# A change to a kernel

A Trainium2 kernel in raw Bass. Each change is traced through the code before it is run; then its result is given, and at the end why.

## The inputs

From the reference program:

~~~python
kernel_name = 'mk_conv_preact_d2_conv_nchw96_8468e6'
~~~

The reference program's inputs, by name, type and shape:

~~~text
x: float32 [4, 96, 256, 256]
L0_conv_Wq: float32 [96, 96]
L0_conv_bq: float32 [96]
L0_conv_Wk: float32 [96, 96]
L0_conv_bk: float32 [96]
L0_conv_Wv: float32 [96, 96]
L0_conv_bv: float32 [96]
L0_conv_Wp: float32 [96, 96]
L0_conv_bp: float32 [96]
L0_conv_lepe_w: float32 [96, 1, 3, 3]
L0_conv_lepe_b: float32 [96]
L1_conv_in_proj_w: float32 [192, 96]
L1_conv_conv_w: float32 [96, 1, 3, 3]
L1_conv_conv_b: float32 [96]
L1_conv_x_proj_w: float32 [2, 8, 96]
L1_conv_dt_proj_w: float32 [2, 96, 6]
L1_conv_dt_proj_b: float32 [2, 96]
L1_conv_A_logs: float32 [192, 1]
L1_conv_Ds: float32 [192]
L1_conv_out_norm_w: float32 [96]
L1_conv_out_norm_b: float32 [96]
L1_conv_out_proj_w: float32 [96, 96]
L1_conv_scale_w: float32 [1, 96, 1, 1]
~~~

## The kernel

This version passes the check below. Parts that the changes do not touch are left out, as marked.

~~~python
from contextlib import ExitStack, contextmanager
import numpy as np
import concourse.bass as bass
from concourse import mybir
F32 = mybir.dt.float32
U32 = mybir.dt.uint32
ALU = mybir.AluOpType
ACT = mybir.ActivationFunctionType
AX = mybir.AxisListType
B, C, H, W = 4, 96, 256, 256
GS = 8
P = GS * GS
GH, GW = H // GS, W // GS
NW = B * GH * GW
# ... lines 15 to 19 left out
R = 6
# ... lines 21 to 23 left out
def unit_constants():
# ... lines 25 to 36 left out
    group = np.kron(np.eye(C // 3), np.ones((3, 3))).astype(np.float32) / np.float32(3)
# ... lines 38 to 42 left out
class Core:
# ... lines 44 to 47 left out
    def sb(self, name, shape, dt=F32):
        return self.ctx.enter_context(self.nc.sbuf_tensor(name, shape, dt))
# ... lines 50 to 54 left out
    def apart(self, eng):
        eng.sem_inc(self.passed, 1)
# ... lines 57 to 63 left out
def setup_weights(core, w):
    nc, d = core.nc, core.d
    with core.stage() as k:
# ... lines 67 to 85 left out
        loads = [
# ... lines 87 to 90 left out
            (w["wd"][C:C + 1, :, :], d["dtb"]), (w["inw"][:], d["in_w_t"]), (w["wo"][:], d["wo_t"]),
# ... lines 92 to 94 left out
        with nc.Block() as block:
            @block.sync
            def _(sp):
                for to, src in loads:
                    sp.dma_start(to, src).then_inc(loaded, 16)
# ... lines 100 to 103 left out
            def _(dve):
                dve.wait_ge(loaded, 16 * len(loads))
                nc.vector.tensor_tensor(bsum[:], bvl[:, 0:1], bvl[:, 1:2], ALU.add).then_inc(summed, 1)
                nc.vector.tensor_tensor(w["dsum"][:], ds[:, 0:1], ds[:, 1:2], ALU.add)
# ... lines 108 to 117 left out
                nc.vector.tensor_tensor(crow[:], p2[0:1, 0:C], bp[:], ALU.add).then_inc(crow_ready, 1)
                dve.wait_ge(powed, 1)
                nc.vector.tensor_scalar(w["nega"][:], aexp[:], -1.0, None, ALU.mult).then_inc(stored, 1)
# ... lines 121 to 135 left out
def image_stats(core, w, stats, pooled, wconv):
# ... lines 137 to 140 left out
    with core.stage() as k:
        xin = k.sb("a_x", [C, SLOTS, RT])
        x_in = [k.sem(f"a_x_in{s}") for s in range(SLOTS)]
# ... lines 144 to 149 left out
        with nc.Block() as block:
            @block.scalar
            def _(act):
                act.sem_inc(copied, 2)
# ... lines 154 to 167 left out
            def _(pe):
                pe.sem_inc(multiplied, 2)
# ... lines 170 to 180 left out
            def _(sp):
                sp.dma_start(shifts[:], d["shifts"]).then_inc(shifts_in, 16)
                with sp.Fori(0, B) as b:
                    with sp.Fori(0, GH // SLOTS) as g:
                        for s in range(SLOTS):
                            sp.wait_ge(x_free, b * GH + g * SLOTS + (s + 1))
                            sp.dma_start(xin[:, s, :], x[:, b, g * SLOTS + s, :]).then_inc(x_in[s], 16)
            @block.vector
            def _(dve):
                dve.sem_inc(x_free, SLOTS)
                with dve.Fori(0, NT // SLOTS) as g:
                    for s in range(SLOTS):
                        dve.wait_ge(x_in[s], g * 16 + 16)
# ... lines 194 to 201 left out
def group_coefficients(core, w, name, stats, gscale, gbias):
    nc = core.nc
    with core.stage() as k:
# ... lines 205 to 210 left out
        step, grouped, rooted = k.sem(name + "step"), k.sem(name + "grouped"), k.sem(name + "rooted")
        per = NT // B * 24
        with nc.Block() as block:
            @block.vector
            def _(dve):
# ... lines 216 to 219 left out
                nc.vector.tensor_tensor(var[:], mv[:, :, 0], mv[:, :, 0], ALU.mult)
                nc.vector.tensor_copy(s2[:, 0, :], mv[:, :, 0]).then_inc(step, 1)
                dve.wait_ge(step, 2)
                nc.vector.tensor_tensor(s2[:, 1, :], var[:], mv[:, :, 1], ALU.add).then_inc(step, 1)
# ... lines 224 to 226 left out
                nc.vector.tensor_tensor(var[:], gs[:, 0, :], gs[:, 0, :], ALU.mult).then_inc(step, 1)
# ... lines 228 to 230 left out
                nc.vector.tensor_scalar(var[:], std[:], GEPS, None, ALU.add).then_inc(step, 1)
# ... lines 232 to 234 left out
                nc.vector.tensor_tensor(std[:], gscale[:], gscale[:], ALU.mult).then_inc(step, 1)
                dve.wait_ge(step, 9)
                nc.vector.scalar_tensor_tensor(mv[:, :, 0], std[:], -0.5, var[:], ALU.mult, ALU.mult).then_inc(step, 1)
                dve.wait_ge(step, 10)
                nc.vector.scalar_tensor_tensor(gscale[:], mv[:, :, 0], 1.5, gscale[:], ALU.add, ALU.mult
                                               ).then_inc(step, 1)
                dve.wait_ge(step, 11)
                nc.vector.scalar_tensor_tensor(gbias[:], gs[:, 0, :], -1.0, gscale[:], ALU.mult, ALU.mult)
# ... lines 243 to 251 left out
def top_windows(core, pooled, gscale, gbias, nbr_w, nbr_i):
    nc = core.nc
    T = NW // 128
    HALF = 1024
    with core.stage() as k:
# ... lines 257 to 266 left out
        ps = [k.ps(f"sim{i}", [128, HALF]) for i in range(4)]
        normed, own_ready, sim, copied, step, kept, exped, fin = (
            k.sem("b_" + n) for n in ("normed", "own_ready", "sim", "copied", "step", "kept", "exped", "fin"))
        Q = NW // HALF
        with nc.Block() as block:
# ... lines 272 to 280 left out
            def _(pe):
                pe.sem_inc(sim, Q)
                pe.wait_ge(normed, 1)
                with pe.Fori(0, T // 2) as i:
                    for u in range(2):
                        pe.wait_ge(own_ready, i * 2 + (u + 1))
                        for q in range(Q):
                            pe.wait_ge(copied, (i * 2 + u) * Q + q)
                            for h in range(2):
                                mm = nc.tensor.matmul(ps[q][:, h * 512:(h + 1) * 512], own[:, u, :],
                                                      pooled[:, q * HALF + h * 512:q * HALF + (h + 1) * 512],
# ... lines 292 to 294 left out
            def _(act):
                act.sem_inc(copied, Q - 1)
                act.sem_inc(kept, 2)
                with act.Fori(0, T // 2) as i:
                    for u in range(2):
                        act.wait_ge(kept, i * 2 + (u + 1))
                        for q in range(Q):
                            act.wait_ge(sim, (i * 2 + u) * Q + (q + 1 + Q))
                            nc.scalar.copy(score[:, u, q * HALF:(q + 1) * HALF], ps[q][:]).then_inc(copied, 1)
                act.wait_ge(step, 1)
                nc.scalar.activation(ex[:], diff[:], ACT.Exp).then_inc(exped, 1)
            @block.vector
            def _(dve):
                for b in range(B):
                    sl = pooled[:, b * GH * GW:(b + 1) * GH * GW]
                    last = nc.vector.tensor_scalar(sl, sl, gscale[:, b:b + 1], gbias[:, b:b + 1],
                                                   ALU.mult, ALU.add)
# ... lines 312 to 327 left out
                dve.wait_ge(exped, 1)
                nc.vector.tensor_reduce(tot[:], ex[:], AX.X, ALU.add).then_inc(step, 1)
# ... lines 330 to 332 left out
                nc.vector.tensor_tensor(nbr_w[:], ex[:], rtot[:].unsqueeze(2).to_broadcast([128, T, TOPK]), ALU.mult)
def window_convs(core, w, wconv, gscale, gbias):
# ... lines 335 to 338 left out
    Q = 8
# ... lines 340 to 344 left out
    with core.stage() as k:
# ... lines 346 to 353 left out
        x_in = [k.sem(f"l_x_in{q}") for q in range(Q)]
        part_out = [k.sem(f"l_part_out{q}") for q in range(Q)]
        xg_out = [k.sem(f"l_xg_out{s}") for s in range(NS)]
        (coef_set, xn_ready, turned, turned_dve, turned_act, conved, conved_dve, conved_act, back, back_out,
         projected, added, ones, freed) = (
            k.sem("l_" + n) for n in ("coef_set", "xn_ready", "turned", "turned_dve", "turned_act", "conved",
                                      "conved_dve", "conved_act", "back", "back_out", "projected", "added",
                                      "ones", "freed"))
# ... lines 362 to 365 left out
        with nc.Block() as block:
            @block.sync
            def _(sp):
                with sp.Fori(0, B) as b:
                    with sp.Fori(0, M) as m:
                        for q in range(Q):
                            sp.wait_ge(freed, (b * M + m) * Q + (q + 1))
                            sp.dma_start(xr[:, q, :], x[:, b, m * Q + q, :]).then_inc(x_in[q], 16)
            @block.scalar
            def _(act):
                act.sem_inc(back_out, 2)
                act.sem_inc(conved_act, 1)
                for s in range(NS):
                    act.sem_inc(xg_out[s], 16)
                with act.Fori(0, B) as b:
# ... lines 381 to 383 left out
                    with act.Fori(0, M) as m:
                        j = b * M + m
                        for q in range(Q + 1):
                            if q < Q:
                                act.wait_ge(x_in[q], j * 16 + 16)
# ... lines 389 to 405 left out
                        for g in range(TG):
                            act.wait_ge(back, j * TG + (g + 1))
                            if g == 0:
                                act.wait_ge(ones, 1)
# ... lines 410 to 413 left out
            def _(dve):
                dve.sem_inc(conved_dve, 1)
                dve.sem_inc(added, 2)
                nc.vector.memset(lc[C:C + 1, :, :], 1.0).then_inc(ones, 1)
                with dve.Fori(0, B * M) as j:
# ... lines 419 to 424 left out
                    for g in range(TG):
                        q, s = g // GPR, g % GPR
                        dve.wait_ge(projected, j * TG + (g + 1))
                        res = xr[:, q, :].rearrange("c (r n k) -> c n r k", r=GS, k=GS)[:, s * 8:(s + 1) * 8]
                        nc.vector.tensor_tensor(res, pw[g % 2][:], res, ALU.add).then_inc(added, 1)
            @block.gpsimd
            def _(pool):
                pool.sem_inc(freed, Q)
                with pool.Fori(0, B * M) as j:
                    for q in range(Q + 1):
# ... lines 435 to 438 left out
                        if q:
                            pool.wait_ge(part_out[q - 1], j * 16 + 16)
                            pool.sem_inc(freed, 1)
            @block.tensor
            def _(pe):
                def project(j, g):
                    pe.wait_ge(back_out, j * TG + (g + 3))
                    pe.wait_ge(added, j * TG + (g + 1))
                    nc.tensor.matmul(pw[g % 2][:].rearrange("c n r k -> c (n r k)"), w["wp1"][:], lc[:, g % 2, :],
                                     start=True, stop=True).then_inc(projected, 1)
                pe.wait_ge(ones, 1)
# ... lines 450 to 484 left out
def attend(core, w, stats, nbr_w, nbr_i, gscale, gbias):
    nc, d = core.nc, core.d
    UW = 16
    UT = UW * P
    N = NW // UW
    UPR = GW // UW
    SLOTS = 4
    BODY = SLOTS * UPR
# ... lines 493 to 496 left out
    assert BODY * UW == 128 and BODY == 2 * QUARTERS
# ... lines 498 to 502 left out
    with core.stage() as k:
# ... lines 504 to 509 left out
        rs = k.sb("d_rs", [128, 2, 8])
# ... lines 511 to 521 left out
        p_o = k.ps("d_p_o", [C, UW, GS, GS])
        xw_in, cx_in, pr_in, x1_out = ([k.sem(f"d_{n}{s}") for s in range(SLOTS)]
                                       for n in ("xw_in", "cx_in", "pr_in", "x1_out"))
        (ones, queries, queries_out, scores, maxed, centred, exped, softmaxed, p_ready, values, values_out,
         turned, turned_out, attended, added, x1_ready) = (
            k.sem("d_" + n) for n in ("ones", "queries", "queries_out", "scores", "maxed", "centred", "exped",
# ... lines 528 to 536 left out
        def mixes(n, i):
            return not isinstance(n, int) or 0 <= n < N - AHEAD * BODY
# ... lines 539 to 541 left out
        def units(step):
            def over(eng):
                for j in range(-2, BODY):
                    step(j, j % BODY, j // BODY, lambda m: m >= 0)
                with eng.Fori(1, T - AHEAD) as i:
                    for k in range(BODY):
                        step(i * BODY + k, k, i, lambda m: True)
                for j in range(N - AHEAD * BODY, N + 3):
                    step(j, j % BODY, j // BODY, lambda m: m < N)
            return over
        def landed(i, k):
            return (i + k // BODY) * 16 + 16
        def slot(k):
            return k % BODY // UPR
        with nc.Block() as block:
# ... lines 557 to 599 left out
            def _(pe):
                def make_queries(n, k, i):
                    if k % UPR == 0:
                        pe.wait_ge(xw_in[slot(k)], landed(i, k))
                    if k % BODY == 0:
                        pe.wait_ge(cur_set, i + k // BODY + 1)
                    wait(pe, queries_out, n)
                    for h in range(2):
                        lo = (k % UPR) * UW + h * 8
                        row = xw[:, slot(k), :].rearrange("c (r n k) -> c n r k", r=GS, k=GS)
# ... lines 610 to 612 left out
                def make_values(n, k, h):
                    wait(pe, values_out, n * 2 + h)
                    for j in range(4):
                        lo = (k % UPR) * UW + (h * 4 + j) * 2
                        mm = nc.tensor.matmul(p_v[:, j * C:(j + 1) * C],
                                              cx[0:C, slot(k), lo:lo + 2, :].rearrange("c n s -> c (n s)"),
                                              w["wvp"][:], start=True, stop=True)
                    mm.then_inc(values, 1)
                def score(n, k, i):
                    if k % UPR == 0:
                        pe.wait_ge(cx_in[slot(k)], landed(i, k))
                    pe.wait_ge(queries_out, n + 1)
                    wait(pe, centred, n - 1)
                    for v in range(UW):
                        half, col = v // 2 % 2, 2 * (v // 4) + v % 2
                        mm = nc.tensor.matmul(p_s[k % 2][half * P:(half + 1) * P, col, :],
                                              tq[:, k % 2, v * P:(v + 1) * P],
                                              cx[:, slot(k), (k % UPR) * UW + v, :], start=True, stop=True)
# ... lines 631 to 639 left out
                def apply(n, k):
# ... lines 641 to 643 left out
                    for j in range(UW // 2):
                        mm = nc.tensor.matmul(
                            p_o[:, 2 * j:2 * j + 2, :, :].rearrange("c n r k -> c (n r k)"), vt[:, k % 2, j, :],
# ... lines 647 to 662 left out
                pe.wait_ge(ones, 1)
                units(step)(pe)
            @block.scalar
            def _(act):
# ... lines 667 to 674 left out
                for s in range(2):
                    act.sem_inc(ctx_done[s], 16)
# ... lines 677 to 683 left out
                act.wait_ge(ones, 1)
                act.wait_ge(spread, 1)
                set_current(0)
                def step(n, k, i, live):
# ... lines 688 to 702 left out
                    if live(n + 1):
                        act.wait_ge(centred, n + 2)
                        e = ex[:, (k + 1) % 2, :, :]
                        nc.scalar.activation(e, e, ACT.Exp, scale=SCALE).then_inc(exped, 1)
                    if mixes(n, i) and k % 2:
                        store_ctx(i + AHEAD, k // 2)
                    if k == BODY - 3 and (not isinstance(n, int) or 0 <= n < N - BODY):
# ... lines 710 to 712 left out
            def _(dve):
                nc.vector.memset(at[:], 0.0)
                nc.vector.memset(cx[C:C + 1, :, :, :], 1.0).then_inc(ones, 1)
                for h in range(QUARTERS):
                    ins = nc.vector.tensor_scalar(every[:, :, h, :], nbr_i[:], float(QUARTERS), float(h),
                                                  ALU.mult, ALU.add)
                ins.then_inc(every_set, 1)
                dve.wait_ge(folded, 1)
                for b in range(B):
                    per = slice(b * (T // B), (b + 1) * (T // B))
                    nc.vector.tensor_copy(scales[:, per], gscale[:, b:b + 1].to_broadcast([C, T // B]))
                    ins = nc.vector.tensor_scalar(biases[:, per], p_t[:, b:b + 1].to_broadcast([C + 1, T // B]),
                                                  w["gb"][:, 0:1], None, ALU.add)
                ins.then_inc(spread, 1)
                def mix(t, h, j):
                    s, wj = h % 2, nbr_w[:, t, j:j + 1]
                    to = rows_near[:, s, 0, :]
                    if j == 0:
                        dve.wait_ge(got[s], t * (QUARTERS // 2 * 16 * TOPK) + (h // 2 + 1) * 16 * TOPK)
                        ins = nc.vector.tensor_scalar(to, to, wj, None, ALU.mult)
                    else:
                        dve.wait_ge(summed, t * (QUARTERS * TOPK) + (h * TOPK + j))
                        ins = nc.vector.scalar_tensor_tensor(to, rows_near[:, s, j, :], wj, to, ALU.mult, ALU.add)
# ... lines 736 to 740 left out
                def step(n, k, i, live):
# ... lines 742 to 751 left out
                    if live(n - 2):
                        o, q = n - 2, k - 2
                        half = q % UPR
                        if half == 0:
                            dve.wait_ge(pr_in[slot(q)], landed(i, q))
                        dve.wait_ge(attended, o + 1)
                        rows = pr[:, slot(q), :].rearrange("c (r w) -> c r w", r=GS)
                        res = rows[:, :, half * 128:half * 128 + 128].rearrange("c r (n k) -> c n r k", k=GS)
                        nc.vector.tensor_tensor(res, p_o[:], res, ALU.add).then_inc(added, 1)
                        dve.wait_ge(added, o + 1)
                        for h in range(2):
                            st = stats[:, bass.ds(o * 12 + h * 6, 6)] if not isinstance(o, int) else \
                                stats[:, o * 12 + h * 6:o * 12 + h * 6 + 6]
                            ins = nc.vector.bn_stats(st, rows[:, h * 4:h * 4 + 4, half * 128:half * 128 + 128])
# ... lines 766 to 768 left out
                    if live(m):
                        dve.wait_ge(exped, m + 1)
                        nc.vector.tensor_reduce(sm[:, s, :], ex[:, s, :, :], AX.X, ALU.add).then_inc(softmaxed, 1)
                        dve.wait_ge(softmaxed, m * 2 + 1)
                        nc.vector.reciprocal(rs[:, s, :], sm[:, s, :]).then_inc(softmaxed, 1)
                        dve.wait_ge(softmaxed, m * 2 + 2)
                        nc.vector.tensor_tensor(pn[:, s, :, :], ex[:, s, :, :],
                                                rs[:, s, :].unsqueeze(2).to_broadcast([128, 8, P]),
                                                ALU.mult).then_inc(p_ready, 1)
# ... lines 778 to 792 left out
HALF = 1024
TILE = 2 * HALF
# ... lines 795 to 799 left out
def image_units(n, body, step, start=lambda b: None, ahead=2, behind=0):
    def over(eng):
        with eng.Fori(0, B) as b:
            start(b)
            for j in range(-ahead, body):
                step(b * n + j, j % body, b, j // body, lambda o, j=j: j + o >= 0)
            with eng.Fori(1, n // body - 1) as i:
                for j in range(body):
                    step(b * n + i * body + j, j, b, i, lambda o: True)
            for j in range(n - body, n + behind):
                step(b * n + j, j % body, b, j // body, lambda o, j=j: 0 <= j + o < n)
    return over
def project_in(core, w, gscale, gbias):
    nc, d = core.nc, core.d
    x1, xc, zs = tokens(d["x1"]), tokens(d["xc"]), tokens(d["zs"])
    PER = NTILE // B
    with core.stage() as k:
# ... lines 817 to 822 left out
        px = [k.ps(f"p_px{i}", [C, HALF]) for i in range(2)]
        pz = [k.ps(f"p_pz{i}", [C, HALF]) for i in range(2)]
        x_in = [k.sem(f"p_x_in{s}") for s in range(4)]
# ... lines 826 to 828 left out
        with nc.Block() as block:
            @block.sync
            def _(sp):
                with sp.Fori(0, NTILE // 4) as i:
                    for s in range(4):
                        sp.wait_ge(made, i * 8 + (2 * s + 2))
                        sp.dma_start(xi[:, s, :], x1[:, i * 4 + s, :]).then_inc(x_in[s], 16)
            @block.tensor
            def _(pe):
                pe.sem_inc(made, 8)
# ... lines 839 to 843 left out
                with pe.Fori(0, B) as b:
                    pe.wait_ge(w_set, b + 1)
                    core.apart(pe)
                    with pe.Fori(0, PER // 4) as i:
                        for s in range(4):
                            pe.wait_ge(x_in[s], b * (PER // 4 * 16) + i * 16 + 16)
                            for h in range(2):
# ... lines 851 to 853 left out
                                for p, lo in ((px, 0), (pz, C)):
                                    for q in range(2):
                                        mm = nc.tensor.matmul(
                                            p[h][:, q * 512:(q + 1) * 512], wcur[:, lo:lo + C],
                                            xi[:, s, h * HALF + q * 512:h * HALF + (q + 1) * 512],
# ... lines 859 to 861 left out
            def _(dve):
                dve.sem_inc(xc_ready, 2)
# ... lines 864 to 867 left out
                with dve.Fori(0, B) as b:
                    dve.wait_ge(made, b * (2 * PER) + 8)
                    nc.vector.tensor_scalar(wcur[:], w["inw"][:], gscale[:, bass.ds(b, 1)], None, ALU.mult
# ... lines 871 to 876 left out
                    with dve.Fori(0, PER // 2) as i:
                        for s in range(2):
                            dve.wait_ge(xc_out[s], b * (PER // 2 * 16) + i * 16)
                            for h in range(2):
                                dve.wait_ge(made, b * (2 * PER) + i * 4 + (2 * s + h + 9))
                                nc.vector.tensor_scalar(xo[:, s, h * HALF:(h + 1) * HALF], px[h][:],
                                                        bcur[:, 0:1], None, ALU.add).then_inc(xc_ready, 1)
            @block.scalar
            def _(act):
                nc.scalar.preload_act_table(ACT.Silu)
                act.sem_inc(zs_ready, 2)
                with act.Fori(0, B) as b:
                    act.wait_ge(b_set, b + 1)
                    with act.Fori(0, PER // 2) as i:
                        for s in range(2):
                            act.wait_ge(zs_out[s], b * (PER // 2 * 16) + i * 16)
                            for h in range(2):
                                act.wait_ge(made, b * (2 * PER) + i * 4 + (2 * s + h + 9))
                                nc.scalar.activation(zo[:, s, h * HALF:(h + 1) * HALF], pz[h][:], ACT.Silu,
                                                     bias=bcur[:, 1:2]).then_inc(zs_ready, 1)
            @block.gpsimd
            def _(pool):
                with pool.Fori(0, NTILE // 2) as i:
                    for s in range(2):
                        for ready, outs, to, src in ((xc_ready, xc_out, xc, xo), (zs_ready, zs_out, zs, zo)):
                            pool.wait_ge(ready, i * 4 + (2 * s + 4))
                            core.apart(pool)
                            pool.dma_start(to[:, i * 2 + s, :], src[:, s, :]).then_inc(outs[s], 16)
# ... lines 905 to 907 left out
def image_convs(core, w):
# ... lines 909 to 916 left out
    with core.stage() as k:
# ... lines 918 to 935 left out
        x_in = [k.sem(f"v_x_in{s}") for s in range(3)]
        u_out = [k.sem(f"v_u_out{s}") for s in range(2)]
        STEPS = 6
        with nc.Block() as block:
            @block.sync
            def _(sp):
# ... lines 942 to 944 left out
                for to, src in loads:
                    sp.dma_start(to, src).then_inc(consts, 16)
                sp.wait_ge(zeroed, 1)
                with sp.Fori(0, C // STEPS) as i:
                    for j in range(STEPS):
                        sp.wait_ge(made, i * (STEPS * GROUPS) + (j + 1) * GROUPS)
                        for t in range(T):
                            sp.dma_start(xi[:, j % 3, t, :, 1:W + 1], halves[i * STEPS + j, :, t, :, :]
                                         ).then_inc(x_in[j % 3], 16)
# ... lines 954 to 964 left out
            def _(dve):
# ... lines 966 to 968 left out
                with dve.Fori(0, C // 2) as i:
                    for s in range(2):
# ... lines 971 to 973 left out
                        for dy in range(3):
                            if dy:
                                dve.wait_ge(built, (i * 2 + s) * 2 + dy)
                            for dx in range(3):
                                tap = taps[:, bass.ds(i * 18 + (s * 9 + dy * 3 + dx), 1)]
                                to = band[:, s, dx, :]
                                if dy == 0:
                                    ins = nc.vector.tensor_scalar(to, rows[:, dy, :], tap, None, ALU.mult)
                                else:
                                    ins = nc.vector.scalar_tensor_tensor(to, rows[:, dy, :], tap, to,
                                                                         ALU.mult, ALU.add)
                            ins.then_inc(banded if dy == 2 else built, 1)
                for dy in range(3):
                    if dy:
                        dve.wait_ge(seam_built, dy)
                    for g in range(NS):
                        for dx in range(3):
                            tap = seam_taps[:, g, dy * 3 + dx:dy * 3 + dx + 1]
                            to = seam_band[:, g, dx, :]
                            if dy == 0:
                                ins = nc.vector.tensor_scalar(to, seams[:, dy, :], tap, None, ALU.mult)
                            else:
                                ins = nc.vector.scalar_tensor_tensor(to, seams[:, dy, :], tap, to,
                                                                     ALU.mult, ALU.add)
                    ins.then_inc(seam_built, 1)
            @block.tensor
            def _(pe):
                pe.sem_inc(made, 3 * GROUPS)
                with pe.Fori(0, C // STEPS) as i:
                    for j in range(STEPS):
                        pe.wait_ge(banded, i * STEPS + (j + 1))
                        pe.wait_ge(x_in[j % 3], (i * 2 + (j // 3 + 1)) * (16 * T))
# ... lines 1006 to 1019 left out
                    for dx in range(3):
                        mm = nc.tensor.matmul(pc[g % (2 * GROUPS)][0:MS, 0, :], seam_band[:, g, dx, :],
                                              seam_x[:, g, dx:dx + W], start=(dx == 0), stop=(dx == 2))
                    mm.then_inc(seam_made, 1)
            @block.scalar
            def _(act):
                nc.scalar.preload_act_table(ACT.Silu)
                act.sem_inc(acted, 2 * GROUPS)
                with act.Fori(0, C // 2) as i:
                    for s in range(2):
                        act.wait_ge(freed, i * 2 + (s + 1))
                        for g in range(GROUPS):
                            act.wait_ge(made, i * (2 * GROUPS) + ((s + 3) * GROUPS + g + 1))
                            nc.scalar.activation(uo[:, s, g // 2, g % 2 * 2:g % 2 * 2 + 2, :],
                                                 pc[s * GROUPS + g][:],
                                                 ACT.Silu, bias=cbc[:, s:s + 1]).then_inc(acted, 1)
                for g in range(NS):
                    act.wait_ge(seam_made, g + 1)
                    nc.scalar.activation(seam_u[:, g, :], pc[g % (2 * GROUPS)][0:MS, 0, :], ACT.Silu,
                                         bias=seam_cb[:, g:g + 1]).then_inc(seam_acted, 1)
            @block.gpsimd
            def _(pool):
                pool.sem_inc(freed, 2)
                with pool.Fori(0, C // 2) as i:
                    for s in range(2):
                        pool.wait_ge(acted, i * (2 * GROUPS) + (s + 3) * GROUPS)
                        for t in range(T):
                            row = t * 128 + t
                            pool.dma_start(u[i * 2 + s, :, row:row + 127, :].rearrange("b p w -> p b w"),
                                           uo[t:t + 127, s, t, :, :]).then_inc(u_out[s], 16)
                        pool.wait_ge(u_out[s], i * (16 * T) + 16 * T)
                        pool.sem_inc(freed, 1)
                for s in range(2):
                    pool.wait_ge(u_out[s], C // 2 * 16 * T)
def scan_pass(core, w, way):
    nc, d = core.nc, core.d
    u, yf, y = tokens(d["u"]), tokens(d["yf"]), tokens(d["y"])
    PER = NTILE // B
    N = 2 * PER
    SLOTS = 4
    BODY = 2 * SLOTS
    DEEP = 4
    n_ = f"s{way}_"
    with core.stage() as k:
        ui = k.sb(n_ + "ui", [C + 1, SLOTS, TILE])
        fi = k.sb(n_ + "fi", [C, SLOTS, TILE]) if way else None
        yo = k.sb(n_ + "yo", [C, 2, TILE])
        ex = k.sb(n_ + "ex", [C, 2, HALF])
        dl = k.sb(n_ + "dl", [C, 2, HALF])
# ... lines 1069 to 1084 stand in the diff
            return b * (PER // SLOTS * 16) + (i + k // BODY) * 16 + 16
        def half(k, n=HALF):
            h = k % 2 if way == 0 else 1 - k % 2
            return slice(h * n, (h + 1) * n)
        def slot(k):
            return k % BODY // 2
        def place(t):
            return t if way == 0 else NTILE - 1 - t
        with nc.Block() as block:
            @block.sync
            def _(sp):
                def load(t, s):
                    sp.dma_start(ui[0:C, s, :], u[:, place(t), :]).then_inc(u_in[s], 16)
                    if way:
                        sp.dma_start(fi[:, s, :], yf[:, place(t), :]).then_inc(f_in[s], 16)
                def store(t, s):
                    sp.wait_ge(y_ready, t * 2 + 3)
                    core.apart(sp)
                    sp.dma_start((yf if way == 0 else y)[:, place(t), :], yo[:, s % 2, :]).then_inc(y_out[s % 2], 16)
                for s in range(2):
                    sp.sem_inc(y_out[s], 16)
                for s in range(SLOTS):
                    load(s, s)
                with sp.Fori(0, NTILE // SLOTS - 1) as i:
                    for s in range(SLOTS):
                        t = i * SLOTS + s
                        store(t, s)
                        load(t + SLOTS, s)
                for s in range(SLOTS):
                    store(NTILE - SLOTS + s, s)
                for s in range(2):
                    sp.wait_ge(y_out[s], NTILE // 2 * 16 + 16)
            @block.tensor
            def _(pe):
                def product(p, lhs, k, rows):
                    for q in range(2):
                        lo = half(k).start + q * 512
                        mm = nc.tensor.matmul(p[:, q * 512:(q + 1) * 512], lhs, ui[0:rows, slot(k), lo:lo + 512],
                                              start=True, stop=True)
                    return mm
                def step(m, k, b, i, live):
                    if live(0):
                        pe.wait_ge(bu, m + 1)
                        product(p_b, w["bc"][:, way, 0, :], k, C).then_inc(b_made, 1)
                    if live(3):
                        kk = k + 3
                        if kk % 2 == 0:
                            pe.wait_ge(u_in[slot(kk)], landed(b, i, kk))
# ... lines 1133 to 1142 stand in the diff
            @block.scalar
            def _(act):
                nc.scalar.preload_act_table_set("natural_log_exp_and_others")
                def step(m, k, b, i, live):
                    kk = k + 2
                    e = ex[:, (k + 3) % 2, :]
                    if live(3):
                        act.wait_ge(raw, m + 4)
                        nc.scalar.activation(e, p_d[(k + 3) % 2][:], ACT.Abs).then_inc(sized, 1)
                    if live(2):
                        act.wait_ge(delta, m + 5)
                        nc.scalar.activation(da[:, kk % DEEP, :], dl[:, kk % 2, :], ACT.Exp,
                                             scale=w["nega"][:, way:way + 1]).then_inc(decays, 1)
# ... lines 1156 to 1162 stand in the diff
                        act.wait_ge(exped, m + 4)
                        nc.scalar.activation(e, e, ACT.Ln, bias=1.0).then_inc(logged, 1)
                units(step)(act)
            @block.gpsimd
            def _(pool):
                def step(m, k, b, i, live):
                    if live(2):
                        kk = k + 2
# ... lines 1171 to 1183 stand in the diff
                dve.sem_inc(delta, 2)
                dve.sem_inc(y_ready, 1)
                dve.sem_inc(bu, 1)
                dve.sem_inc(seen, 1)
# ... lines 1188 to 1194 stand in the diff
                    if live(0):
                        d = db[:, k % DEEP, :]
                        dve.wait_ge(gained, m + 1)
                        dve.wait_ge(b_made, m + 1)
                        nc.vector.tensor_tensor(d, d, p_b[:], ALU.mult).then_inc(bu, 1)
                        dve.wait_ge(decays, m + 1)
                    if live(2):
                        kk = k % 2
                        dve.wait_ge(logged, m + 3)
                        nc.vector.scalar_tensor_tensor(dl[:, kk, :], p_d[kk][:], 0.0, ex[:, kk, :],
                                                       ALU.max, ALU.add).then_inc(delta, 1)
                    if live(0):
                        dve.wait_ge(bu, m + 2)
                        r = slice(None) if way == 0 else slice(None, None, -1)
                        before = hs[:, (k + 1) % 2, HALF - 1:HALF] if way == 0 else hs[:, (k + 1) % 2, 0:1]
                        nc.vector.tensor_tensor_scan(hs[:, k % 2, r], da[:, k % DEEP, r], db[:, k % DEEP, r], before,
                                                     ALU.mult, ALU.add).then_inc(scanned, 1)
                        dve.wait_ge(scanned, m + 1)
                        dve.wait_ge(c_made, m + 1)
                        if k % 2 == 0:
# ... lines 1215 to 1226 stand in the diff
    x1, y, zs = tokens(d["x1"]), tokens(d["y"]), tokens(d["zs"])
    out = d["out"].rearrange("b c h w -> c b (h w)").rearrange("c b (t n) -> c b t n", n=TILE)
    PER = NTILE // B
    SLOTS = 4
    BODY = 2 * SLOTS
# ... lines 1232 to 1238 stand in the diff
        p_o = k.ps("o_p_o", [C, HALF])
        y_in, x_in, z_in, out_done = ([k.sem(f"o_{n}{s}") for s in range(SLOTS)]
                                      for n in ("y_in", "x_in", "z_in", "out_done"))
        (eps_set, centred, squared, vared, logged, rooted, normed, affine, gated, projected, finished) = (
            k.sem("o_" + n) for n in ("eps_set", "centred", "squared", "vared", "logged", "rooted", "normed",
                                      "affine", "gated", "projected", "finished"))
        def landed(b, i, k):
            return b * (PER // SLOTS * 16) + (i + k // BODY) * 16 + 16
        def slot(k):
            return k % BODY // 2
        def half(k):
            return slice(k % 2 * HALF, (k % 2 + 1) * HALF)
        with nc.Block() as block:
            @block.sync
            def _(sp):
                def load(t, s):
                    sp.dma_start(yi[:, s, :], y[:, t, :]).then_inc(y_in[s], 16)
                    sp.dma_start(zi[:, s, :], zs[:, t, :]).then_inc(z_in[s], 16)
                    sp.dma_start(xi[:, s, :], x1[:, t, :]).then_inc(x_in[s], 16)
                def tiles(b, i, more):
                    for s in range(SLOTS):
                        t = b * PER + i * SLOTS + s
                        sp.wait_ge(finished, t * 2 + 3)
                        core.apart(sp)
                        sp.dma_start(out[:, b, i * SLOTS + s, :], xi[:, s, :]).then_inc(out_done[s], 16)
                        if more or s == 0:
                            last = (s - 1) % SLOTS
                            sp.wait_ge(out_done[last], b * (PER // SLOTS * 16) + i * 16 + (32 if s else 16))
                            load(t + SLOTS - 1, last)
                for s in range(SLOTS):
                    sp.sem_inc(out_done[s], 16)
                for s in range(SLOTS - 1):
                    load(s, s)
                with sp.Fori(0, B - 1) as b:
                    with sp.Fori(0, PER // SLOTS) as i:
                        tiles(b, i, True)
                with sp.Fori(0, PER // SLOTS - 1) as i:
                    tiles(B - 1, i, True)
                tiles(B - 1, PER // SLOTS - 1, False)
                for s in range(SLOTS):
# ... lines 1279 to 1285 stand in the diff
                                              start=True, stop=True)
                    mm.then_inc(done, 1)
                def step(m, k, b, i, live):
                    if live(2):
                        kk = k + 2
                        if kk % 2 == 0:
# ... lines 1292 to 1306 stand in the diff
                act.wait_ge(eps_set, 1)
                def step(m, k, b, i, live):
                    r = rs[:, (k + 1) % 2, :]
                    if live(1):
                        act.wait_ge(vared, m + 2)
                        nc.scalar.activation(r, p_v[:], ACT.Ln, bias=eps[:, 0:1]).then_inc(logged, 1)
                    if live(2):
                        act.wait_ge(centred, m + 3)
                        nc.scalar.activation(sq[:, k % 2, :], p_y[k % 2][:], ACT.Square).then_inc(squared, 1)
                    if live(1):
                        act.wait_ge(logged, m + 2)
                        nc.scalar.activation(r, r, ACT.Exp, scale=-0.5).then_inc(rooted, 1)
                image_units(N, BODY, step)(act)
            @block.vector
            def _(dve):
                dve.sem_inc(normed, 2)
# ... lines 1323 to 1332 stand in the diff
                    if live(1):
                        kk = (k + 1) % 2
                        dve.wait_ge(rooted, m + 2)
                        dve.wait_ge(gated, m + 1)
                        nc.vector.tensor_tensor(tn[:, kk, :], p_y[kk][:], rs[:, kk, :], ALU.mult).then_inc(normed, 1)
# ... lines 1338 to 1344 stand in the diff
                def step(m, k, b, i, live):
                    if live(1):
                        kk = k + 1
# ... lines 1348 to 1355 stand in the diff
    with ExitStack() as ctx:
        core = Core(nc, ctx, dram)
        w = {n: core.sb("w_" + n, s) for n, s in dict(
            ident=[128, 128], group=[C, C], centre=[C, C], mean=[C, C], g=[C, C + 1], gb=[C + 1, 1],
            wvp=[C, C], wp1=[C + 1, C], lepe=[128, C * 9], wd=[C + 1, 2, C], bc=[C, 2, 2, C],
            nega=[C, 2], dsum=[C, 1], inw=[C, 2 * C], wo=[C, C], onwb=[C, 2], scale=[C, 1]).items()}
        gscale, gbias = core.sb("gscale", [C, B]), core.sb("gbias", [C, B])
        nbr_w = core.sb("nbr_w", [128, NW // 128, TOPK])
        nbr_i = core.sb("nbr_i", [128, NW // 128, TOPK], U32)
        setup_weights(core, w)
        with ExitStack() as early:
            wconv = early.enter_context(nc.sbuf_tensor("wconv", [128, C * 128], F32))
            with ExitStack() as pool:
                stats = pool.enter_context(nc.sbuf_tensor("stats", [C, NT * 24], F32))
                pooled = pool.enter_context(nc.sbuf_tensor("pooled", [C, NW], F32))
                image_stats(core, w, stats, pooled, wconv)
                group_coefficients(core, w, "g0", stats, gscale, gbias)
                top_windows(core, pooled, gscale, gbias, nbr_w, nbr_i)
            if upto < 2:
                return
            window_convs(core, w, wconv, gscale, gbias)
        if upto < 3:
            return
        with ExitStack() as pool:
            stats = pool.enter_context(nc.sbuf_tensor("stats1", [C, NT * 24], F32))
            attend(core, w, stats, nbr_w, nbr_i, gscale, gbias)
            group_coefficients(core, w, "g1", stats, gscale, gbias)
        if upto < 4:
            return
        project_in(core, w, gscale, gbias)
        if upto < 5:
            return
        image_convs(core, w)
        if upto < 6:
            return
        scan_pass(core, w, 0)
        if upto < 7:
            return
        scan_pass(core, w, 1)
        if upto < 8:
            return
        norm_gate_out(core, w)
def declare(nc, d):
    for name, shape in dict(xg=(NW, C * P), ctx=(NW, C * P), part=(C, NT, RT), x1=(C, NT, RT), xc=(C, B * H, W),
                            u=(C, B * H, W), yf=(C, B * L), y=(C, B * L), zs=(C, B * L)).items():
        d[name] = nc.dram_tensor("mid_" + name, shape, F32, kind="Internal").ap()
def arrays(i):
    f = lambda a: np.ascontiguousarray(a)
# ... lines 1404 to 1419 left out
    out.update(seam_taps=f(np.repeat(cw.transpose(1, 0, 2), B * 4, axis=0)),
               seam_cb=f(np.repeat(cbias.T, B * 2, axis=0)))
# ... lines 1422 to 1434 left out
~~~

## The check

Each version is built for the chip and then run in the instruction-level simulator with its race detector on. The run must end, and the outputs must be finite and agree with the reference within bounds. A version can fail by a data race, a semaphore race, a deadlock, NaN or inf, wrong values, a read of memory that it has not written, or a refusal by the build. The simulator fills memory that was never written with NaN and refuses most reads of bytes that still belong to an earlier tile.

## Change 1, to the kernel above

~~~diff
--- before.py
+++ after.py
@@ -1069,16 +1069,16 @@
         da = k.sb(n_ + "da", [C, DEEP, HALF])
         db = k.sb(n_ + "db", [C, DEEP, HALF])
         hs = k.sb(n_ + "hs", [C, 2, HALF])
-        us = k.sb(n_ + "us", [C, DEEP, HALF]) if way else None
+        us = None if way else k.sb(n_ + "us", [C, DEEP, HALF])
         p_d = [k.ps(f"{n_}p_d{i}", [C, HALF]) for i in range(2)]
         p_b = k.ps(n_ + "p_b", [C, HALF])
         p_c = k.ps(n_ + "p_c", [C, HALF])
         u_in, f_in = ([k.sem(f"{n_}{n}{s}") for s in range(SLOTS)] for n in ("u_in", "f_in"))
         y_out = [k.sem(f"{n_}y_out{s}") for s in range(2)]
-        (ones, raw, b_made, c_made, sized, exped, logged, delta, decays, gained, bu, scanned, y_ready, skip, skipped,
+        (ones, raw, b_made, c_made, sized, exped, logged, delta, decays, gained, bu, scanned, y_ready, skip,
          cleared, seen) = (
             k.sem(n_ + n) for n in ("ones", "raw", "b_made", "c_made", "sized", "exped", "logged", "delta", "decays", "gained",
-                                    "bu", "scanned", "y_ready", "skip", "skipped", "cleared", "seen"))
+                                    "bu", "scanned", "y_ready", "skip", "cleared", "seen"))
         def units(step, start=lambda b: None):
             return image_units(N, BODY, step, start, ahead=3)
         def landed(b, i, k):
@@ -1133,10 +1133,7 @@
                         pe.wait_ge(delta, m + 4)
                         product(p_d[kk % 2], w["wd"][:, way, :], kk, C + 1).then_inc(raw, 1)
                     if live(0):
-                        if way:
-                            pe.wait_ge(seen, m + 1)
-                        else:
-                            pe.wait_ge(y_ready, m + 1)
+                        pe.wait_ge(seen, m + 1)
                         product(p_c, w["bc"][:, way, 1, :], k, C).then_inc(c_made, 1)
                 pe.wait_ge(ones, 1)
                 units(step)(pe)
@@ -1156,7 +1153,7 @@
                     if live(3):
                         act.wait_ge(sized, m + 4)
                         nc.scalar.activation(e, e, ACT.Exp, scale=-1.0).then_inc(exped, 1)
-                    if live(2) and way:
+                    if live(2) and way == 0:
                         nc.scalar.activation(us[:, kk % DEEP, :], ui[0:C, slot(kk), half(kk)], ACT.Identity,
                                              scale=w["dsum"][:, 0:1]).then_inc(skip, 1)
                     if live(3):
@@ -1171,13 +1168,17 @@
                         pool.wait_ge(delta, m + 5)
                         nc.gpsimd.tensor_tensor(db[:, kk % DEEP, :], dl[:, kk % 2, :], ui[0:C, slot(kk), half(kk)],
                                                 ALU.mult).then_inc(gained, 1)
-                        if way:
-                            pool.wait_ge(skip, m + 3)
-                            if kk % 2 == 0:
-                                pool.wait_ge(f_in[slot(kk)], landed(b, i, kk))
-                            us_ = us[:, kk % DEEP, :]
-                            nc.gpsimd.tensor_tensor(us_, us_, fi[:, slot(kk), half(kk)], ALU.add
-                                                    ).then_inc(skipped, 1)
+                    if live(0):
+                        pool.wait_ge(seen, m + 2)
+                        to = yo[:, k // 2 % 2, half(k)]
+                        if way == 0:
+                            pool.wait_ge(skip, m + 1)
+                            more = us[:, k % DEEP, :]
+                        else:
+                            if k % 2 == 0:
+                                pool.wait_ge(f_in[slot(k)], landed(b, i, k))
+                            more = fi[:, slot(k), half(k)]
+                        nc.gpsimd.tensor_tensor(to, to, more, ALU.add).then_inc(y_ready, 1)
                 units(step)(pool)
             @block.vector
             def _(dve):
@@ -1188,7 +1189,7 @@
                 nc.vector.memset(ui[C:C + 1, :, :], 1.0).then_inc(ones, 1)
                 def start(b):
                     last = HALF - 1 if way == 0 else 0
-                    dve.wait_ge(y_ready, b * N + 1)
+                    dve.wait_ge(seen, b * N + 1)
                     nc.vector.memset(hs[:, 1, last:last + 1], 0.0).then_inc(cleared, 1)
                     dve.wait_ge(cleared, b + 1)
                 def step(m, k, b, i, live):
@@ -1215,12 +1216,7 @@
                             dve.wait_ge(y_out[k // 2 % 2], b * (PER // 2 * 16) + i * (SLOTS // 2 * 16)
                                         + (k // 4 * 16 + 16))
                         to = yo[:, k // 2 % 2, half(k)]
-                        nc.vector.tensor_tensor(to, hs[:, k % 2, :], p_c[:], ALU.mult).then_inc(
-                            seen if way else y_ready, 1)
-                        if way:
-                            dve.wait_ge(seen, m + 2)
-                            dve.wait_ge(skipped, m + 1)
-                            nc.vector.tensor_tensor(to, to, us[:, k % DEEP, :], ALU.add).then_inc(y_ready, 1)
+                        nc.vector.tensor_tensor(to, hs[:, k % 2, :], p_c[:], ALU.mult).then_inc(seen, 1)
                 units(step, start)(dve)
 def norm_gate_out(core, w):
     nc, d = core.nc, core.d
@@ -1232,7 +1228,8 @@
     N = 2 * PER
     with core.stage() as k:
         yi, xi, zi = (k.sb("o_" + n, [C, SLOTS, TILE]) for n in ("yi", "xi", "zi"))
-        sq, rs, tn, gt = (k.sb("o_" + n, [C, 2, HALF]) for n in ("sq", "rs", "tn", "gt"))
+        sq, rs, tn = (k.sb("o_" + n, [C, 2, HALF]) for n in ("sq", "rs", "tn"))
+        gt = k.sb("o_gt", [C, 4, HALF])
         eps = k.sb("o_eps", [C, 1])
         p_y = [k.ps(f"o_p_y{i}", [C, HALF]) for i in range(2)]
         p_v = k.ps("o_p_v", [C, HALF])
@@ -1279,7 +1276,7 @@
                     sp.wait_ge(out_done[s], NTILE // SLOTS * 16 + 16)
             @block.tensor
             def _(pe):
-                pe.sem_inc(projected, 1)
+                pe.sem_inc(projected, 4)
                 def product(p, lhs, rhs, done):
                     for q in range(2):
                         mm = nc.tensor.matmul(p[:, q * 512:(q + 1) * 512], lhs, rhs[:, q * 512:(q + 1) * 512],
@@ -1292,15 +1289,15 @@
                             pe.wait_ge(y_in[slot(kk)], landed(b, i, kk))
                         pe.wait_ge(normed, m + 3)
                         product(p_y[kk % 2], w["centre"][:], yi[:, slot(kk), half(kk)], centred)
-                    if live(0):
-                        pe.wait_ge(gated, m + 2)
-                        pe.wait_ge(finished, m + 1)
-                        product(p_o, w["wo"][:], gt[:, k % 2, :], projected)
+                    if live(-1):
+                        pe.wait_ge(gated, m + 1)
+                        pe.wait_ge(finished, m)
+                        product(p_o, w["wo"][:], gt[:, (k - 1) % 4, :], projected)
                     if live(2):
                         pe.wait_ge(squared, m + 3)
                         pe.wait_ge(logged, m + 2)
                         product(p_v, w["mean"][:], sq[:, k % 2, :], vared)
-                image_units(N, BODY, step)(pe)
+                image_units(N, BODY, step, behind=1)(pe)
             @block.scalar
             def _(act):
                 nc.scalar.preload_act_table_set("natural_log_exp_and_others")
@@ -1323,10 +1320,10 @@
                 dve.sem_inc(finished, 1)
                 nc.vector.memset(eps[:], GEPS).then_inc(eps_set, 1)
                 def step(m, k, b, i, live):
-                    if live(-1):
-                        kk = (k - 1) % BODY
-                        dve.wait_ge(x_in[slot(kk)], landed(b, i, k - 1))
-                        dve.wait_ge(projected, m + 1)
+                    if live(-2):
+                        kk = (k - 2) % BODY
+                        dve.wait_ge(x_in[slot(kk)], landed(b, i, k - 2))
+                        dve.wait_ge(projected, m + 3)
                         x = xi[:, slot(kk), half(kk)]
                         nc.vector.scalar_tensor_tensor(x, p_o[:], w["scale"][:, 0:1], x, ALU.mult, ALU.add
                                                        ).then_inc(finished, 1)
@@ -1338,7 +1335,7 @@
                         dve.wait_ge(normed, m + 4)
                         nc.vector.tensor_scalar(tn[:, kk, :], tn[:, kk, :], w["onwb"][:, 0:1], w["onwb"][:, 1:2],
                                                 ALU.mult, ALU.add).then_inc(affine, 1)
-                image_units(N, BODY, step, behind=1)(dve)
+                image_units(N, BODY, step, behind=2)(dve)
             @block.gpsimd
             def _(pool):
                 pool.sem_inc(gated, 1)
@@ -1348,8 +1345,8 @@
                         if kk % 2 == 0:
                             pool.wait_ge(z_in[slot(kk)], landed(b, i, kk))
                         pool.wait_ge(affine, m + 2)
-                        pool.wait_ge(projected, m + 1)
-                        nc.gpsimd.tensor_tensor(gt[:, kk % 2, :], tn[:, kk % 2, :], zi[:, slot(kk), half(kk)],
+                        pool.wait_ge(projected, m + 2)
+                        nc.gpsimd.tensor_tensor(gt[:, kk % 4, :], tn[:, kk % 2, :], zi[:, slot(kk), half(kk)],
                                                 ALU.mult).then_inc(gated, 1)
                 image_units(N, BODY, step)(pool)
 def program(nc, dram, upto=99):
~~~

### Trace

1. The diff, hunk by hunk.
 - Scan buffers: `us` `[C, DEEP, HALF]` now exists for way 0 instead of way 1; semaphore `skipped` goes.
 - PE: `p_c` product waits `seen, m + 1` both ways.
 - ACT: the `us` write (dsum times `ui`) runs for way 0.
 - Pool: the old `us += fi` goes; a new `live(0)` block adds `us` (way 0) or `fi` (way 1) into `yo` and increments `y_ready`.
 - DVE: `start` waits `seen`; the `yo` product increments `seen`; the final add goes.
 - norm_gate_out: `gt` grows from 2 to 4 slots; `projected` starts at 4; PE projects element m-1; DVE finishes element m-2; Pool waits `projected, m + 2` and writes `gt[kk % 4]`.

2. Is the arithmetic still the same? Way 0 stores scan*c + dsum*u in `yf`; way 1 stores scan*c + `fi`, where `fi` is loaded from `yf`. The total is both scans plus one dsum*u, as before, with a different addition order only. `fi` is allocated by `if way`, and way 0 never names it on Pool. Closed.

3. `seen` and `p_c`. `seen` starts at 1 and DVE adds 1 per half, so after half m it is m+2. PE step m waits m+1, meaning the product of m-1 has read `p_c`. Pool waits m+2, meaning `yo` half m is written. `start(b)` waits b*N+1, meaning the last `hs` read of the previous image is done. These counts close.

4. `y_ready` and `yo`. It starts at 1, and Pool adds 1 per half. For tile 0 SP waits 3: both adds done. For tile t it waits 2t+3, right at the last tile too. DVE's rewrite of `yo` slot t%2 waits `y_out` at k even: for k=0 16 (the initial increment), for k=4 32, which is the store of tile 0. That store waited for Pool's adds. Closed. DVE's initial increment of `y_ready` precedes its initial `seen`, which Pool waits beyond, so the increments are ordered.

5. `ui` and `fi` reuse. `load(t + SLOTS, s)` follows SP's wait on `y_ready` 2t+3. In way 0 Pool's add waited `skip, m + 1`, so ACT's read of `ui` is done; Pool's own reads for `gained` come before. In way 1 Pool reads `fi` after `f_in` at `landed(b, i, k)` (k=0: 16) and its increment comes on completion. Closed.

6. `us` reuse in way 0: who orders ACT's rewrite behind Pool's read? ACT step m writes `us[:, kk % DEEP, :]` for element m+2. With DEEP = 4 this is the slot of element m-2, whose reader is now Pool step m-2 in `nc.gpsimd.tensor_tensor(to, to, more, ALU.add)`. For m=2: ACT writes element 4 into slot 0; Pool reads slot 0 for element 0 in its step 0.
 - ACT waits in step 2 before the write: `raw` 6, `delta` 7, `sized` 6. None is a Pool increment.
 - `delta` 7 (start 2, element 4 is the fifth) comes from DVE step 2. Before it DVE waits `gained, m + 1` = 3.
 - `gained` 3 is element 2, made in Pool step 0. There the `gained` instruction comes first and the `live(0)` add after it. So `gained` 3 does not cover the add of element 0. It would take `gained` 4, element 3, and DVE waits that only in step 3.
 - Pool's add waits `seen` 2 from DVE step 0, which orders the add behind DVE, not DVE or ACT behind the add.

7. Does an indirect edge close it? The add's own increment is on `y_ready`, and only SP waits on it. Two paths lead on from SP.
 - `y_out` into DVE: at even step m' it covers adds up to m'-3. At `delta` in step m, the latest such wait is in step m-1 or m-2, covering at most add m-4. For m=2 it was step 0, served by the initial increment.
 - `u_in` into PE: tile t+4 is loaded after adds 2t and 2t+1. PE's product of element m+3 on tile t+4 therefore covers at most add m-4. For m=2, element 5 is in tile 2, one of the first four loads, which wait on nothing.
 - PE's other relevant waits are `delta`, `bu` and `seen`, all from DVE. `bu` rests on `gained` of its own element, again ahead of the add.
 In a middle trip, m=10: ACT writes element 12 into slot 0, Pool reads element 8 from slot 0, and the paths cover adds only up to 5, or at most 6. The gap repeats on every trip to the last.

8. Was the old use ordered? In way 1 the last reader was DVE's add of m-2 in its step m-2, and `delta` for m+2 came from DVE step m behind it on the same queue; DVE also waited `skipped, m + 1`, covering Pool. The removed block carried that closing wait. ACT and Pool are separate instruction streams synchronised only by semaphores, as the Trainium skill's architecture page states. DVE work between `seen` and `delta` gives Pool time, but that is timing, not an edge. The write/read pair is unordered.

9. `da` and `db` for comparison. ACT's `da` of m+2 replaces m-2, read by the scan in DVE step m-2; Pool's `db` of m+2 waits `delta` of DVE step m, behind the same scan. Both are ordered. Only `us` is exposed.

10. norm_gate_out counts. `projected` starts at 4, element n gives n+5. DVE for m-2 waits m+3: exact. Pool writes element m+1 over m-3 and waits m+2: exact. `gated` of n gives n+2; PE for m-1 waits m+1: exact. `finished` of n gives n+2; PE waits m, element m-2 done reading `p_o`: exact. At k=0 the slot (0-1)%4 = 3 matches element 7. Tails: PE `behind=1` reaches element N-1 at j=N; DVE `behind=2` reaches it at j=N+1.

11. Can the extra lag deadlock? PE needs tile (m+2)/2 at even m; SP loads it after `finished` of element m-3, which DVE does at the head of step m-1, needing PE's projection in step m-2. Earlier DVE steps need `p_y` only up to element m-1. No cycle. `landed(b, i, k - 2)` at k=0 in the middle loop gives the previous group's count, matching slot(6)=3.

12. Space is no concern: `gt` gains 8 KiB in a stage of about 136 KiB, and way 0 of the scan holds 120 KiB. The new Pool operands `yo`, `us`, `fi` are all SBUF, which GpSimd may use.

13. Weighing: arithmetic, `yo`, `fi`, `gt` and the new counts hold. The one fault is ACT's write of `us` element m+2 against Pool's read of element m-2 in way 0, first met at m=2, with no chain of waits between. Values would likely come out right by timing, so the race detector is where it should fail: a data race in SBUF.

Verdict before the run: it fails with a data race (chance of passing: 10 in 100).

### Result

The version failed with a data race.

~~~text
RaceCondition: Single-core race (core 0)
WRITE(s0_us) without proper synchronization with prior op READ(s0_us) which is Pool instruction #1129, but this WRITE is only synchronized with Pool instructions through #1128.
Prior Instruction I-8680 :  PL TensorTensor wait:S[s0_skip]>=R[Pool_tmp_8677] out=[dt.float32@s0_yo_set:[[4096, 96], [1, 1024]]] in=[dt.float32@s0_yo_set:[[4096, 96], [1, 1024]], dt.float32@s0_us_set:[[4096, 96], [1, 1024]]] op=AluOpType.add  update:S[s0_y_ready]++1
Current Instruction I-8430 : ACT Activation out=[dt.float32@s0_us_set:[[4096, 96], [1, 1024]]] in=[dt.float32@s0_ui_set+4096:[[8192, 96], [1, 1024]], 0, dt.float32@w_dsum_set:[[1, 96], [1, 1]], 0] func=ActivationFunctionType.Identity  update:S[s0_skip]++1
~~~

## Trying a fix

Step 6 found this: ACT's `s0_us` write, I-8430, races Pool's `s0_us` read, I-8680 (#1129). Synchronisation through #1128 reaches the preceding `gained` multiply, not the add. Putting each step's add first makes the existing `gained` to `delta` chain cover it without new counts.

~~~diff
--- before.py
+++ after.py
@@ -1164,9 +1164,4 @@
             def _(pool):
                 def step(m, k, b, i, live):
-                    if live(2):
-                        kk = k + 2
-                        pool.wait_ge(delta, m + 5)
-                        nc.gpsimd.tensor_tensor(db[:, kk % DEEP, :], dl[:, kk % 2, :], ui[0:C, slot(kk), half(kk)],
-                                                ALU.mult).then_inc(gained, 1)
                     if live(0):
                         pool.wait_ge(seen, m + 2)
@@ -1180,4 +1175,9 @@
                             more = fi[:, slot(k), half(k)]
                         nc.gpsimd.tensor_tensor(to, to, more, ALU.add).then_inc(y_ready, 1)
+                    if live(2):
+                        kk = k + 2
+                        pool.wait_ge(delta, m + 5)
+                        nc.gpsimd.tensor_tensor(db[:, kk % DEEP, :], dl[:, kk % 2, :], ui[0:C, slot(kk), half(kk)],
+                                                ALU.mult).then_inc(gained, 1)
                 units(step)(pool)
             @block.vector
~~~

`gained` for element m now follows the add of m-2. DVE waits for it before issuing `delta` for m+2, which ACT awaits before rewriting `us`. Across images, the last `gained` covers the add of N-3. Pool now needs `seen` for m before multiplying m+2, but DVE step m needs only element m, so no cycle appears. No count or buffer changes; a second hidden race in the output stage is the main risk. Chance of passing: 88 in 100.

The patched version passed the check.

The pass confirms that the reordered Pool step closes the race and that no second fault shows, though the patched version was not run on a chip. It cures the fault with a real edge. It gives up an overlap: the multiply for element m+2 can no longer start before DVE's product for element m is ready. Way 1 gets the same order, though it has no `us` to protect. The output stage needed no edit.

## Why change 1 failed

The rule is that an overwrite must be ordered behind the slot's last reader, which between ACT and Pool here takes a chain of waits. The race detector enforces it, and the Trainium skill's architecture page says engines synchronise only through semaphores. Before the change, DVE read `us` last and posted `delta` later on its own queue, so ACT's existing wait sufficed. A chip would be exposed too if Pool ran late, though no run shows wrong values there.

The trace in hindsight. The forecast before the first run was right, and step 6 decided it. Step 7 ruled out the detours through SP; recounted at m=10, both the `y_out` and `u_in` paths cover adds up to 5, within its stated bound. The failing result settles the `us` suspicion. The pass of the patched version bears out the counts of step 10 and the no-deadlock finding of step 11, whose lines it leaves unchanged. Step 13's "Values would likely come out right by timing" is an estimate that no run tested.

To carry over. When the last read of a rotating buffer moves to another engine, follow the writer's waits back to that read or, as in the patch, to a later compute instruction on the same queue. A semaphore posted by an earlier instruction of the same reader's step does not cover it.
